# A change to a kernel

A Trainium2 kernel in raw Bass. Each change is traced through the code before it is run; then its result is given, and at the end why.

## The inputs

From the reference program:

~~~python
kernel_name = 'mk_seq_preln_d1_jaxref_r4_a006e2'
~~~

The reference program's inputs, by name, type and shape:

~~~text
L0_attn_x: float32 [2, 2048, 256]
L0_attn_wq: float32 [256, 256]
L0_attn_bq: float32 [256]
L0_attn_wk: float32 [256, 256]
L0_attn_bk: float32 [256]
L0_attn_wv: float32 [256, 256]
L0_attn_bv: float32 [256]
L0_attn_wo: float32 [256, 256]
L0_attn_bo: float32 [256]
L0_attn_w3d: float32 [3, 256]
L0_attn_b3d: float32 [3]
L0_ffn_gate_w: float32 [8, 256]
L0_ffn_gate_bias: float32 [8]
L0_ffn_w1: float32 [8, 256, 256]
L0_ffn_w3: float32 [8, 256, 256]
L0_ffn_w2: float32 [8, 256, 256]
L0_ffn_sw1: float32 [512, 256]
L0_ffn_sw3: float32 [512, 256]
L0_ffn_sw2: float32 [256, 512]
~~~

## The kernel

This version passes the check below. Parts that the changes do not touch are left out, as marked.

~~~python
import concourse.bass as bass
from concourse import mybir
from contextlib import ExitStack
P = 128
NB, S, D = 2, 2048, 256
NT = NB * S // P
TB = S // P
GT = 4
GB = TB // GT
KC = D // P
MW = D + 4
# ... lines 12 to 19 stand in the diff
NS = 512
MC = NS // P
NSLOT = NT * TOPK + NX - 1
N_CHOSEN = 21
RW = D + 6
# ... lines 25 to 32 left out
i32 = mybir.dt.int32
# ... lines 34 to 36 left out
AX = mybir.AxisListType
# ... lines 38 to 41 left out
def attention_and_experts(nc, x, wv, bv, woT, bo, w3dT, b3d, gateT, gate_bias, wT, sw13T, sw2T, out):
    x_v = x.rearrange("b (t p) d -> p (b t) d", p=P)
    out_v = out.rearrange("b (t p) d -> p (b t) d", p=P)
    xs = nc.dram_tensor("slots_in", (NSLOT * P, RW), f32, kind="Internal").ap()
    ys = nc.dram_tensor("token_out", ((TOPK * NT + NSLOT) * P, D), f32, kind="Internal").ap()
# ... lines 47 to 49 left out
    X = outer.enter_context(nc.sbuf_tensor("X", [P, NT, RW], f32))
    st1 = outer.enter_context(nc.sbuf_tensor("st1", [P, NT, 6], f32))
    with ExitStack() as ctx:
        def sb(name, shape, dt=f32):
            return ctx.enter_context(nc.sbuf_tensor(name, shape, dt))
        def sem(name):
            return ctx.enter_context(nc.semaphore(name))
        w3_raw = sb("w3_raw", [P, KC, MW - D])
        mean_of = sb("mean_of", [P, P])
        wst = sb("wst", [P, KC, 6])
        wmv = sb("wmv", [P, KC, 2])
        M_hi = sb("M_hi", [P, KC, MW], f32r)
        M_lo = sb("M_lo", [P, KC, MW], f32r)
        bv_col = sb("bv_col", [P, KC])
        bv_all = sb("bv_all", [P, KC, P])
# ... lines 65 to 71 stand in the diff
        no_row = sb("no_row", [P, NSLOT])
        one_zero = sb("one_zero", [P, TB, 2])
        st = sb("st", [P, TB, 6])
        mv = sb("mv", [P, TB, 2])
        std = sb("std", [P, TB])
        rstd = sb("rstd", [P, TB])
# ... lines 78 to 94 stand in the diff
        QT = sb("QT", [P, S], f32r)
        KTh = sb("KTh", [P, S], f32r)
        KTl = sb("KTl", [P, S], f32r)
        E = sb("E", [P, TRI])
        rden = sb("rden", [P, GT])
        with ExitStack() as first:
            def early(name, shape):
# ... lines 102 to 115 stand in the diff
        s_zero = sem("s_zero")
        s_wv = sem("s_wv")
        s_wo = sem("s_wo")
        s_w3 = sem("s_w3")
        s_bcol = sem("s_bcol")
        s_b3 = sem("s_b3")
        s_bo = sem("s_bo")
# ... lines 123 to 125 left out
        s_w3m = sem("s_w3m")
        s_w3c = sem("s_w3c")
        s_Mps = sem("s_Mps")
        s_const = sem("s_const")
        s_cps = sem("s_cps")
        s_bv = sem("s_bv")
        s_shift = sem("s_shift")
# ... lines 133 to 135 left out
        s_st = sem("s_st")
# ... lines 137 to 139 left out
        s_T = sem("s_T")
        s_xth = sem("s_xth")
        s_xtl = sem("s_xtl")
        s_vps = [sem(f"s_vps{i}") for i in range(2)]
        s_voh = sem("s_voh")
        s_pos = sem("s_pos")
# ... lines 146 to 154 stand in the diff
        s_dist = sem("s_dist")
        s_exp = sem("s_exp")
        s_eh = sem("s_eh")
        s_eh_act = sem("s_eh_act")
# ... lines 159 to 164 left out
        def off(kt):
            return sum(S - P * k for k in range(kt))
        def block_of(Q, kt):
            q0 = max(P * kt, GT * P * Q)
            w = GT * P * (Q + 1) - q0
            at = off(kt) + q0 - P * kt
            return E[:, at:at + w], q0, w
        blocks = [(Q, kt) for Q in range(GB) for kt in range(GT * Q + GT)]
        NBLK = len(blocks)
        halves = [range(0, GB // 2), range(GB // 2, GB)]
        sq_blocks = [(Q, kt) for half in halves for kt in range(GT * half[-1] + GT)
                     for Q in range(max(kt // GT, half[0]), half[-1] + 1)]
        N_HI_POOL = blocks.index((halves[1][0], 0))
# ... lines 178 to 183 stand in the diff
        @block.sync
        def _(sp):
            for b in range(NB):
                for g in range(GB):
                    n = b * GB + g
                    if b > 0:
                        sp.wait_ge(s_x[g], 16 * b)
                    sp.dma_start(X[:, n * GT:(n + 1) * GT, 0:D], x_v[:, n * GT:(n + 1) * GT, :]).then_inc(s_x[g], 16)
            sp.wait_ge(s_const, 11)
            for i in range(0, NSLOT, 9):
                w = min(9, NSLOT - i)
                sp.dma_start(xs_p[:, i:i + w, :], blank[:, :].unsqueeze(1).to_broadcast([P, w, RW]))\
                  .then_inc(s_zero, 16)
            sp.wait_ge(s_zero, 128)
            sp.dma_start(xs_p[:, :, HOME:HOME + 1], no_row[:, :].unsqueeze(2), allow_slow_non_contiguous=True)\
              .then_inc(s_zero, 16)
            sp.wait_ge(s_zero, 144)
# ... lines 201 to 207 stand in the diff
            pool.memset(one_zero[:, :, 0], 1.0).then_inc(s_const, 1)
            pool.memset(one_zero[:, :, 1], 0.0).then_inc(s_const, 1)
            pool.memset(blank[:, :], 0.0).then_inc(s_const, 1)
            pool.iota(no_row[:, :], pattern=[[P, NSLOT]], base=TOPK * NT * P, channel_multiplier=1,
                      allow_small_or_imprecise_dtypes=True).then_inc(s_const, 1)
            pool.wait_ge(s_const, 9)
            pool.memset(blank[:, FIRST:FIRST + 1], -1.0).then_inc(s_const, 1)
            pool.affine_select(out=ident[:, :], in_=ident[:, :], compare_op=ALU.not_equal, fill=1.0, base=0,
                               pattern=[[-1, P]], channel_multiplier=1).then_inc(s_const, 1)
# ... lines 217 to 224 stand in the diff
                            .then_inc(s_xc, 1)
                def diagonal(kt):
                    blk = E[:, off(kt):off(kt) + P]
                    pool.wait_ge(s_e2, b * NBLK + sq_blocks.index((kt // GT, kt)) + 1 + NQ)
                    pool.affine_select(out=blk, in_=blk, compare_op=ALU.is_ge, fill=1.0e30, base=0,
                                       pattern=[[1, P]], channel_multiplier=-1).then_inc(s_diag, 1)
                    pool.wait_ge(s_diag, 2 * (b * TB + kt) + 1)
                    pool.affine_select(out=blk, in_=blk, compare_op=ALU.not_equal, fill=0.0, base=0,
                                       pattern=[[1, P]], channel_multiplier=-1).then_inc(s_diag, 1)
                def high_part(n):
                    blk, _, w = block_of(*blocks[n])
                    pool.wait_ge(s_exp, b * NBLK + n + 1)
# ... lines 237 to 248 stand in the diff
                    diagonal(kt)
                for n in range(NE, N_HI_POOL):
                    high_part(n)
        @block.scalar
        def _(act):
            act.dma_start(wv_raw[:, :, :], wv.rearrange("(c p) n -> p c n", c=KC)).then_inc(s_wv, 16)
            act.dma_start(woT_raw[:, :, :], woT.rearrange("(c p) n -> p c n", c=KC)).then_inc(s_wo, 16)
            act.dma_start(w3_raw[:, :, 0:3], w3dT.rearrange("(c p) n -> p c n", c=KC)).then_inc(s_w3, 16)
            act.dma_start(bv_col[:, :], bv.rearrange("(c p) -> p c", c=KC), allow_slow_non_contiguous=True)\
               .then_inc(s_bcol, 16)
            act.dma_start(b3_all[:, :], b3d.rearrange("(a n) -> a n", a=1).to_broadcast([P, 3])).then_inc(s_b3, 16)
            act.dma_start(bo_all[:, :], bo.rearrange("(a n) -> a n", a=1).to_broadcast([P, D])).then_inc(s_bo, 16)
            act.wait_ge(s_const, 11)
            for b in range(NB):
                def deviation(g0, n):
                    tiles = slice(g0 * GT, (g0 + n) * GT)
                    act.wait_ge(s_mv, TB * b + (g0 + n) * GT)
                    act.activation(std[:, tiles], mv[:, tiles, 1], ACT.Sqrt, bias=eps_col[:, 0:1]).then_inc(s_std, n)
                def group_hi(g):
# ... lines 268 to 279 stand in the diff
                    if g + 1 < GB:
                        group_hi(g + 1)
                        if b == 0:
                            deviation(g + 1, 1)
                    act.wait_ge(s_rstd, b * GB + g + 1)
                    for j in range(GT):
                        t = g * GT + j
# ... lines 287 to 303 stand in the diff
                    act.wait_ge(s_eb, b * NBLK + n + 1)
                    act.activation(E_hi[:, n % NE, 0:w], blk, ACT.Copy).then_inc(s_eh_act, 1)
                rows = n = 0
# ... lines 307 to 312 stand in the diff
                    rows += GT * half[-1] + GT
                    act.wait_ge(s_dist, b * NROW + rows)
                    for Q in half:
                        for kt in range(GT * Q + GT):
                            blk = block_of(Q, kt)[0]
                            act.activation(blk, blk, ACT.Exp, scale=-SCALE).then_inc(s_exp, 1)
# ... lines 319 to 324 left out
        def _(dve):
            dve.sem_inc(s_xtl, 2 * KC)
            dve.sem_inc(s_vol, GT)
            dve.sem_inc(s_e2, NQ)
            dve.sem_inc(s_x1, 2 * GT)
            def statistics(b, t):
                if t < TB:
                    if t % GT == 0:
                        dve.wait_ge(s_x[t // GT], 16 * b + 16)
                    dve.bn_stats(st[:, t, :], tile_of(X, b * TB + t)).then_inc(s_st, 1)
                if t >= 1:
                    dve.wait_ge(s_st, b * TB + t)
                    dve.bn_aggr(mv[:, t - 1, :], st[:, t - 1, :]).then_inc(s_mv, 1)
            def first_statistics(g):
                for t in range(g * GT, g * GT + GT):
                    if t == g * GT:
                        dve.wait_ge(s_x[g], 16)
                    dve.bn_stats(st[:, t, :], tile_of(X, t)).then_inc(s_st, 1)
                for t in range(g * GT, g * GT + GT):
                    dve.wait_ge(s_st, t + 1)
                    dve.bn_aggr(mv[:, t, :], st[:, t, :]).then_inc(s_mv, 1)
            def over_std(b, g0, n):
                tiles = slice(g0 * GT, (g0 + n) * GT)
                dve.wait_ge(s_std, b * GB + g0 + n)
                dve.reciprocal(rstd[:, tiles], std[:, tiles]).then_inc(s_rstd, n)
            def group_lo(b, g):
                for c in range(KC):
                    dve.wait_ge(s_xth, KC * (b * GB + g) + c + 1)
                    dve.tensor_tensor(XT_lo[:, g % 2, c, :], T_ps[g % 2][c][:, :],
                                      XT_hi[:, g % 2, c, :].bitcast(f32), ALU.subtract).then_inc(s_xtl, 1)
            dve.wait_ge(s_const, 11)
# ... lines 356 to 362 left out
            for c in range(KC):
                dve.wait_ge(s_wmv, c + 1)
                dve.tensor_scalar(wv_raw[:, c, :], wv_raw[:, c, :], wmv[:, c, 0:1], None, ALU.subtract)\
                   .then_inc(s_wc, 1)
            first_statistics(0)
# ... lines 368 to 376 stand in the diff
            first_statistics(1)
            for c in range(KC):
                dve.wait_ge(s_chi, c + 1)
# ... lines 380 to 385 stand in the diff
                        first_statistics(g + 1)
                    if g + 1 < GB:
                        group_lo(b, g + 1)
                        if b == 0:
                            over_std(0, g + 1, 1)
                    if b == 0 and g == 0:
                        dve.wait_ge(s_b3, 16)
                    dve.wait_ge(s_rstd, b * GB + g + 1)
                    for j in range(GT):
                        t = g * GT + j
                        dve.wait_ge(s_voh, b * TB + t + 1)
                        dve.scalar_tensor_tensor(out=pos[:, t, :], in0=V_ps[j][:, D:D + 3], scalar=rstd[:, t:t + 1],
                                                 in1=b3_all[:, :], op0=ALU.mult, op1=ALU.add).then_inc(s_pos, 1)
# ... lines 399 to 465 stand in the diff
                    dve.tensor_scalar(blk, Q_ps[n % NQ][:, 0:w], 0.0, None, ALU.max).then_inc(s_e2, 1)
                def finish(Q, j):
                    t = b * TB + GT * Q + j
                    n = GT * Q + j
                    if j < GT - 1:
                        dve.wait_ge(s_acc, b * (GT - 1) * GB + (GT - 1) * Q + j + 1)
                    else:
                        dve.wait_ge(s_eb, b * NBLK + blocks.index((Q, GT * Q + j)) + 1 + NE)
                    dve.reciprocal(rden[:, j:j + 1], O_ps[Q % 2][j][:, D:D + 1]).then_inc(s_rd, 1)
                    dve.wait_ge(s_rd, b * TB + n + 1)
                    dve.wait_ge(s_xc, t + 1)
                    dve.scalar_tensor_tensor(out=tile_of(X, t), in0=O_ps[Q % 2][j][:, 0:D], scalar=rden[:, j:j + 1],
                                             in1=tile_of(X, t), op0=ALU.mult, op1=ALU.add).then_inc(s_x1, 1)
                    dve.wait_ge(s_x1, t + 1 + 2 * GT)
                    dve.bn_stats(st1[:, t, :], tile_of(X, t))
                def split_lo(n):
                    blk, _, w = block_of(*blocks[n])
# ... lines 483 to 486 left out
                    dve.tensor_tensor(E_lo[:, n % NE, 0:w], blk, E_hi[:, n % NE, 0:w].bitcast(f32),
                                      ALU.subtract).then_inc(s_el, 1)
                for n, (Q, kt) in enumerate(blocks):
                    split_lo(n)
                    if b + 1 < NB and 0 <= n - N_STAT <= TB:
                        statistics(b + 1, n - N_STAT)
                    if Q > 0 and kt < GT - 1:
                        finish(Q - 1, kt)
                        if kt == GT - 2:
                            finish(Q - 1, kt + 1)
                for j in range(GT):
                    finish(GB - 1, j)
                    if b + 1 < NB and j == 1:
                        group_lo(b + 1, 0)
                if b + 1 < NB:
                    over_std(b + 1, 0, GB)
        @block.tensor
        def _(pe):
            pe.sem_inc(s_eb, NE)
            pe.wait_ge(s_const, 11)
            def group_transpose(b, g):
                G = b * GB + g
                pe.wait_ge(s_x[g], 16 * b + 16)
                for c in range(KC):
                    pe.wait_ge(s_xtl, KC * G + c + 1)
                    for j in range(GT):
                        mm = pe.transpose(T_ps[g % 2][c][:, j * P:(j + 1) * P],
                                          X[:, G * GT + j, c * P:(c + 1) * P], ident[:, :])
                    mm.then_inc(s_T, 1)
            def values(b, g, tiles):
                G = b * GB + g
                pe.wait_ge(s_xtl, KC * G + 3 * KC)
                for j in tiles:
                    pe.wait_ge(s_vol, GT * G + j + 1)
                    tok = slice(j * P, (j + 1) * P)
                    out = V_ps[j][:, 0:MW]
                    for c in range(KC):
                        hi, lo = XT_hi[:, g % 2, c, tok], XT_lo[:, g % 2, c, tok]
                        pe.matmul(out, hi, M_hi[:, c, :], start=(c == 0), stop=False)
                        pe.matmul(out, hi, M_lo[:, c, :], start=False, stop=False)
                        mm = pe.matmul(out, lo, M_hi[:, c, :], start=False, stop=(c == KC - 1))
                    mm.then_inc(s_vps[j % 2], 1)
# ... lines 529 to 531 left out
            for ci in range(KC):
                for cd in range(KC):
                    mm = pe.matmul(M_ps[ci][:, 0:D], wv_raw[:, cd, ci * P:(ci + 1) * P], woT_raw[:, cd, :],
                                   start=(cd == 0), stop=(cd == KC - 1))
# ... lines 536 to 543 stand in the diff
                        if g + 1 < GB:
                            group_transpose(0, g + 1)
                        if g == 0:
                            pe.wait_ge(s_M, 4)
                        values(0, g, range(GT))
                    elif g == 0:
                        values(b, 0, range(2))
                        pe.wait_ge(s_x1, b * TB + 2 * GT)
                        group_transpose(b, 1)
                        values(b, 0, range(2, GT))
                    else:
# ... lines 555 to 591 stand in the diff
                        group_transpose(b + 1, 0)
                    pe.wait_ge(s_el, b * NBLK + n + 1)
                    q0 = max(kt, GT * Q)
                    for qt in range(q0, GT * Q + GT):
                        j = qt - GT * Q
                        if kt == 0:
                            pe.wait_ge(s_x1, b * TB + GT * Q + j + 1)
                        cols = slice((qt - q0) * P, (qt - q0 + 1) * P)
                        pe.matmul(O_ps[Q % 2][j][:, 0:D + 2], E_hi[:, n % NE, cols], VO[:, kt, 0:D + 2],
                                  start=(kt == 0), stop=False)
                        pe.matmul(O_ps[Q % 2][j][:, 0:D], E_hi[:, n % NE, cols], VO[:, kt, D + 2:VW],
                                  start=False, stop=False)
                        mm = pe.matmul(O_ps[Q % 2][j][:, 0:D + 2], E_lo[:, n % NE, cols], VO[:, kt, 0:D + 2],
                                       start=False, stop=(kt == qt))
                        if kt == qt and j < GT - 1:
                            mm.then_inc(s_acc, 1)
                    mm.then_inc(s_eb, 1)
    with ExitStack() as ctx:
        def sb(name, shape, dt=f32):
            return ctx.enter_context(nc.sbuf_tensor(name, shape, dt))
        def sem(name):
            return ctx.enter_context(nc.semaphore(name))
        ident = sb("ident2", [P, P])
# ... lines 615 to 644 left out
        before = sb("before", [P, P], bf16)
        ones_b = sb("ones_b", [P, P], bf16)
        one8 = sb("one8", [P, NX])
        n_i = sb("n_i", [P, NX], i32)
        n_j = sb("n_j", [P, NX], i32)
# ... lines 650 to 654 left out
        expert = sb("expert", [P, NSLOT], i32)
        def whole_and_low(name, shape):
            with nc.sbuf_tensor(name + "_raw", shape, f32) as raw:
# ... lines 658 to 663 left out
        with nc.sbuf_tensor("W_hi", [P, KC, NX, 3 * D], f32r) as W_hi:
            with nc.sbuf_tensor("W_raw", [P, KC, NX, 3 * D], f32) as W_raw:
                pass
            with nc.sbuf_tensor("W_lo", [P, KC, NX, 3 * D], f32r) as W_lo:
# ... lines 668 to 670 left out
        with ExitStack() as first:
            def early(name, shape, dt=f32):
                return first.enter_context(nc.sbuf_tensor(name, shape, dt))
            XN = early("XN2", [P, 2, GT, D])
            sg = early("sg", [P, 2, GT * P])
            lgT = sg
            h_hi = early("h_hi", [P, 2, GT * P], f32r)
            with nc.sbuf_tensor("hf", [P, 2, GT * P], f32) as hf:
                pass
            h_lo = early("h_lo", [P, 2, GT * P], f32r)
            XT_hi = early("XT2_hi", [P, 2, KC, GT * P], f32r)
            XT_lo = early("XT2_lo", [P, 2, KC, GT * P], f32r)
        XS = sb("XS", [P, 4, RW])
        XSN = sb("XSN", [P, 2, D])
# ... lines 685 to 692 left out
        bank = [ctx.enter_context(nc.psum_tensor(f"bank{i}", [P, 512], f32)) for i in range(8)]
        TL_ps, L_ps, LT_ps, C_ps = (bank[0:2], bank[2:4]), bank[4:6], bank[6:8], bank[6:8]
        gs_ps = bank[7][:, 256:256 + NX]
        T_ps, G_ps, U_ps, Z_ps = bank[0:2], bank[2:4], bank[4:6], bank[6:8]
        XT_ps, S_ps, HT_ps, Y_ps = bank[0:2], bank[2:4], bank[4:6], bank[6:8]
        s_const = sem("f_const")
# ... lines 699 to 708 left out
        s_T = sem("f_T")
# ... lines 710 to 766 left out
        def _(sp):
# ... lines 768 to 775 left out
            sp.wait_ge(s_T, N_T + KC * HALF)
# ... lines 777 to 790 left out
            for g in range(NG):
                for t in range(g * GT, g * GT + GT):
                    sp.wait_ge(s_y, t + 1)
                    sp.dma_start(out_v[:, t, :], X[:, t, 0:D]).then_inc(s_out, 16)
            sp.wait_ge(s_out, 16 * NT)
        @block.gpsimd
        def _(pool):
            def const(ins):
                ins.then_inc(s_const, 1)
# ... lines 800 to 813 left out
            pool.wait_ge(s_const, 11)
# ... lines 815 to 824 left out
            def scatter(t, k):
                pool.indirect_dma_start(out=xs,
                                        out_offset=bass.IndirectOffsetOnAxis(ap=slot[k][:, t:t + 1], axis=0),
                                        in_=X[:, t, :], in_offset=None).then_inc(s_sc[t // GT], 16)
# ... lines 829 to 839 left out
            def meta_of(i):
# ... lines 841 to 843 left out
                pool.tensor_tensor(home[:, i:i + 1], back[:, i:i + 1], row[:, HOME:HOME + 1], ALU.add).then_inc(s_meta, 1)
# ... lines 845 to 867 left out
        def _(act):
            act.sem_inc(s_ys, 2)
            act.wait_ge(s_const, 13)
            act.wait_ge(s_gate, 32)
            act.activation(gate_hi[:, :, :], gate_raw[:, :, :], ACT.Copy).then_inc(s_whi, 1)
            def logits_hi(G, v):
                for c in range(KC):
                    act.wait_ge(s_T, G * KC + c + 1)
                    act.activation(XT_hi[:, v, c, :], TL_ps[v][c][:, :], ACT.Copy).then_inc(s_xth, 1)
            def logits_copy(G, v):
                act.wait_ge(s_lps, G + 1)
                act.activation(lgT[0:NX, v, :], L_ps[v][0:NX, :], ACT.Copy).then_inc(s_lc, 1)
# ... lines 880 to 882 left out
            act.activation(std[:, :], mv[:, :, 1], ACT.Sqrt, bias=eps_col[:, 0:1]).then_inc(s_std, 1)
# ... lines 884 to 889 left out
            def group_hi(G):
                for c in range(KC):
                    act.wait_ge(s_T, N_T + KC * G + c + 1)
                    act.activation(XT_hi[:, place(G), c, :], T_ps[c][:, :], ACT.Copy).then_inc(s_xth, 1)
# ... lines 894 to 898 left out
            def chunk_hi(n):
# ... lines 900 to 902 left out
                act.activation(h_hi[:, n % 2, :], hf[:, n % 2, :], ACT.Copy).then_inc(s_hh, 1)
            def shared(groups):
                for G in groups:
                    for n in range(MC * G, MC * G + MC):
# ... lines 907 to 910 left out
                        if n < KC * NX:
                            act.activation(W_hi[:, n % KC, n // KC, :], W_raw[:, n % KC, n // KC, :],
                                           ACT.Copy).then_inc(s_wrh, 1)
# ... lines 914 to 950 left out
        def _(dve):
# ... lines 952 to 956 left out
            dve.wait_ge(s_const, 13)
# ... lines 958 to 962 left out
            def logits_lo(G, v):
                for c in range(KC):
                    dve.wait_ge(s_xth, G * KC + c + 1)
                    dve.tensor_tensor(XT_lo[:, v, c, :], TL_ps[v][c][:, :], XT_hi[:, v, c, :].bitcast(f32),
                                      ALU.subtract).then_inc(s_xtl, 1)
# ... lines 968 to 982 left out
            dve.tensor_copy(X[:, :, MEAN], mv[:, :, 0]).then_inc(s_cols, 1)
# ... lines 984 to 999 left out
            step = [0]
            def done(ins):
                step[0] += 1
                ins.then_inc(s_r, 1)
                dve.wait_ge(s_r, step[0])
# ... lines 1005 to 1152 left out
        def _(pe):
# ... lines 1154 to 1158 left out
            def logits_transpose(G, v):
                for c in range(KC):
                    pe.wait_ge(s_xtl, G * KC + c + 1)
                    for j in range(GT):
                        mm = pe.transpose(TL_ps[v][c][:, j * P:(j + 1) * P], X[:, G * GT + j, c * P:(c + 1) * P],
                                          ident[:, :])
                    mm.then_inc(s_T, 1)
            def logits(G, v):
# ... lines 1167 to 1170 left out
                for c in range(KC):
                    mm = three(L_ps[v][0:NX, :], gate_hi[:, c, :], gate_lo[:, c, :], XT_hi[:, v, c, :],
                               XT_lo[:, v, c, :], c == 0, c == KC - 1)
                mm.then_inc(s_lps, 1)
            def turn_logits(v):
                for j in range(GT):
                    mm = pe.transpose(LT_ps[v][:, j * NX:(j + 1) * NX], lgT[0:NX, v, j * P:(j + 1) * P],
# ... lines 1178 to 1182 left out
            for c in range(KC):
                mm = pe.matmul(gs_ps, ones_f[:, :], gate_raw[:, c, :], start=(c == 0), stop=(c == KC - 1))
# ... lines 1185 to 1196 left out
            def group_transpose(G):
                pe.wait_ge(s_xn, N_XN + GT * G + GT)
                for c in range(KC):
                    pe.wait_ge(s_xtl, N_XTL + KC * (G - 1) + c + 1)
                    for j in range(GT):
                        mm = pe.transpose(T_ps[c][:, j * P:(j + 1) * P], XN[:, place(G), j, c * P:(c + 1) * P],
                                          ident[:, :])
                    mm.then_inc(s_T, 1)
            def products(n):
# ... lines 1206 to 1209 left out
                for w, bk, s_ready in ((0, G_ps, s_g), (NS, U_ps, s_u)):
                    rows = slice(w + m * P, w + (m + 1) * P)
                    for c in range(KC):
                        mm = three(bk[n % 2][:, :], sw13_hi[:, c, rows], sw13_lo[:, c, rows],
                                   XT_hi[:, place(G), c, :], XT_lo[:, place(G), c, :], c == 0, c == KC - 1)
                    mm.then_inc(s_ready, 1)
            def outputs(n):
                G, m = n // MC, n % MC
                pe.wait_ge(s_hl, n + 1)
                for j in range(GT):
# ... lines 1220 to 1222 left out
                    mm = three(Z_ps[j // 2][:, (j % 2) * D:(j % 2 + 1) * D], h_hi[:, n % 2, tok],
# ... lines 1224 to 1256 left out
            def transpose_tokens(i, v, slot4, k4):
                pe.wait_ge(s_sn, i + 1)
                pe.wait_ge(s_xsl, i + 1)
                for c in range(KC):
                    mm = pe.transpose(XT_ps[v][:, c * P:(c + 1) * P], XSN[:, i % 2, c * P:(c + 1) * P], ident[:, :])
                mm.then_inc(s_xsT, 1)
            def gate_up(i, v, q):
# ... lines 1264 to 1266 left out
                for c in range(KC):
                    mm = three(S_ps[v][:, :], XST_hi[:, v, c, :], XST_lo[:, v, c, :], w[c][0], w[c][1],
                               c == 0, c == KC - 1)
                mm.then_inc(s_s1, 1)
            def transpose_hidden(i, v):
                pe.wait_ge(s_hr, i + 3)
                pe.wait_ge(s_hTl, i + 1)
                for c in range(KC):
                    mm = pe.transpose(HT_ps[v][:, c * P:(c + 1) * P], hr[:, v, c * P:(c + 1) * P], ident[:, :])
                mm.then_inc(s_hT, 1)
            def down(i, v, q):
# ... lines 1278 to 1280 left out
                for c in range(KC):
                    mm = three(Y_ps[v][:, 0:D], hT_hi[:, v, c, :], hT_lo[:, v, c, :], w[c][0], w[c][1],
# ... lines 1283 to 1322 left out
~~~

## The check

Each version is built for the chip and then run in the instruction-level simulator with its race detector on. The run must end, and the outputs must be finite and agree with the reference within bounds. A version can fail by a data race, a semaphore race, a deadlock, NaN or inf, wrong values, a read of memory that it has not written, or a refusal by the build. The simulator fills memory that was never written with NaN and refuses most reads of bytes that still belong to an earlier tile.

## Change 1, to the kernel above

~~~diff
--- before.py
+++ after.py
@@ -12,8 +12,11 @@
 VW = 2 * D + 2
 TRI = sum(S - P * k for k in range(TB))
 KR = 32
+NR = 2 * KR
+ONE_Q, ONE_K = 27, 29
 NQ = 4
-N_FQ, N_FKH, N_POS = 30, 34, 45
+N_H, N_LH, N_LL, N_FQ, N_POS = 2, 4, 7, 14, 15
+N_ACT = 11
 NE = 8
 NG = NT // GT
 NX, TOPK = 8, 2
@@ -65,7 +68,10 @@
         bo_all = sb("bo_all", [P, D])
         b3_all = sb("b3_all", [P, 3])
         shift = sb("shift", [P, D])
-        one_f = sb("one_f", [1, P])
+        w3_sq = sb("w3_sq", [P, KC, 3])
+        reach = sb("reach", [P, 3])
+        most = sb("most", [P, 2])
+        part = sb("part", [P, 2])
         ident = sb("ident", [P, P])
         eps_col = sb("eps_col", [P, 1])
         blank = sb("blank", [P, RW])
@@ -78,17 +84,15 @@
         VO = sb("VO", [P, TB, VW], f32r)
         pos = sb("pos", [P, TB, 3])
         pmax = sb("pmax", [P, 1])
-        pmax_row = sb("pmax_row", [1, 1])
         pbits = sb("pbits", [P, 1], i32)
         magic = sb("magic", [P, 1])
         hsum = sb("hsum", [P, TB, 3])
-        h = sb("h", [P, TB, 3])
         l = sb("l", [P, TB, 3])
-        lh = sb("lh", [P, TB, 3], f32r)
+        terms = sb("terms", [P, TB, 9])
         t3 = sb("t3", [P, TB, 3])
         t3b = sb("t3b", [P, TB, 3])
-        nrm = sb("nrm", [P, 2, TB])
-        nrm_hi = sb("nrm_hi", [P, 2, TB], f32r)
+        nrm = sb("nrm", [P, TB, 2])
+        nrm2 = sb("nrm2", [P, TB, 2, 2])
         with ExitStack() as first:
             XT_hi = first.enter_context(nc.sbuf_tensor("XT_hi", [P, 2, KC, GT * P], f32r))
             XT_lo = first.enter_context(nc.sbuf_tensor("XT_lo", [P, 2, KC, GT * P], f32r))
@@ -102,14 +106,16 @@
                 return first.enter_context(nc.sbuf_tensor(name, shape, f32))
             wv_raw = early("wv_raw", [P, KC, D])
             woT_raw = early("woT_raw", [P, KC, D])
-            FQ = early("FQ", [P, TB, P])
-            FKh = early("FKh", [P, TB, P])
-            FKl = early("FKl", [P, TB, P])
+            FQ = early("FQ", [P, TB, 2, KR])
+            FK = early("FK", [P, TB, 2, KR])
         E_hi = sb("E_hi", [P, NE, 512], f32r)
         E_lo = sb("E_lo", [P, NE, 512], f32r)
         bank = [ctx.enter_context(nc.psum_tensor(f"a_bank{i}", [P, 512], f32)) for i in range(8)]
         T_ps, V_ps = (bank[0:2], bank[6:8]), bank[2:6]
-        M_ps, c_ps, w3_ps, turn_ps, spread_ps = bank[2:4], bank[4], bank[5], bank[0], bank[1]
+        M_ps = bank[2:4]
+        c_ps = [bank[4 + k][:, 264:264 + P] for k in range(2)]
+        w3_ps, reach_ps = bank[5][:, 400:403], bank[5][:, 404:407]
+        F_ps = bank[4:8]
         O_ps = (bank[0:4], bank[4:8])
         Q_ps = bank[0:4]
         s_x = [sem(f"s_x_group{g}") for g in range(GB)]
@@ -146,9 +152,15 @@
         s_vol = sem("s_vol")
         s_fz = sem("s_fz")
         s_f = sem("s_f")
-        s_pt = sem("s_pt")
+        s_w3q = sem("s_w3q")
+        s_rps = sem("s_rps")
+        s_reach = sem("s_reach")
+        s_part = sem("s_part")
+        s_magic = sem("s_magic")
+        s_fka = sem("s_fka")
         s_ft = sem("s_ft")
         s_fr = sem("s_fr")
+        s_frd = sem("s_frd")
         s_q = sem("s_q")
         s_e2 = sem("s_e2")
         s_diag = sem("s_diag")
@@ -178,6 +190,13 @@
         AHEAD = 3
         N_STAT = NBLK - 6 - TB
         NROW = sum(GT * half[-1] + GT for half in halves)
+        TURNS = [("Q", 0), ("K", 0), ("Q", 1), ("K", 1), ("Q", 2), ("Q", 3), ("K", 2), ("K", 3)]
+        N_FIRST = 3
+        LOW_BY_DVE = 1
+        def copied_by_act(n):
+            return sum((2 if kind == "K" else 1) - (m == LOW_BY_DVE) for m, (kind, _) in enumerate(TURNS[:n]))
+        def columns(g):
+            return slice(g * GT * P, (g + 1) * GT * P)
         def row_of(half, kt):
             q0, q1 = max(P * kt, GT * P * half[0]), GT * P * (half[-1] + 1)
             return E[:, off(kt) + q0 - P * kt:off(kt) + q1 - P * kt]
@@ -201,7 +220,7 @@
         @block.gpsimd
         def _(pool):
             pool.memset(ident[:, :], 0.0).then_inc(s_const, 1)
-            pool.memset(one_f[:, :], 1.0).then_inc(s_const, 1)
+            pool.memset(part[:, :], 0.0).then_inc(s_const, 1)
             pool.memset(eps_col[:, :], EPS).then_inc(s_const, 1)
             pool.memset(mean_of[:, :], 1.0 / D).then_inc(s_const, 1)
             pool.memset(w3_raw[:, :, 3:MW - D], 0.0).then_inc(s_const, 1)
@@ -217,8 +236,15 @@
             for b in range(NB):
                 if b > 0:
                     pool.wait_ge(s_eb, b * NBLK + NE)
-                for F in (FQ, FKh, FKl):
-                    pool.memset(F[:, :, :], 0.0).then_inc(s_fz, 1)
+                for F, at in ((FQ, ONE_Q), (FK, ONE_K)):
+                    pool.memset(F[:, :, :, :], 0.0).then_inc(s_fz, 1)
+                    pool.wait_ge(s_fz, 4 * b + (2 if F is FQ else 4) - 1)
+                    pool.memset(F[:, :, :, at:at + 2], 1.0).then_inc(s_fz, 1)
+                if b == 0:
+                    pool.wait_ge(s_fz, 4)
+                    pool.memset(part[0:KR, 0:1], 1.0).then_inc(s_part, 1)
+                    pool.memset(part[KR:NR, 1:2], 1.0).then_inc(s_part, 1)
+                    pool.wait_ge(s_part, 2)
                 def add_shift(tiles):
                     for t in tiles:
                         pool.tensor_tensor(tile_of(X, b * TB + t), tile_of(X, b * TB + t), shift[:, :], ALU.add)\
@@ -237,12 +263,13 @@
                     pool.wait_ge(s_eb, b * NBLK + n + 1)
                     pool.tensor_copy(E_hi[:, n % NE, 0:w], blk).then_inc(s_eh, 1)
                 half = GT * len(halves[0])
-                pool.wait_ge(s_f, N_POS * (b + 1))
-                pool.wait_ge(s_shift, 1)
-                add_shift(range(TB - GT))
+                pool.wait_ge(s_shift, 2)
+                pool.wait_ge(s_st, TB * (b + 1))
+                for g in range(GB):
+                    pool.wait_ge(s_T, KC * ((b * GB + g) + 1))
+                    add_shift(range(g * GT, g * GT + GT))
                 for kt in range(half):
                     diagonal(kt)
-                add_shift(range(TB - GT, TB))
                 for n in range(NE):
                     high_part(n)
                 for kt in range(half, TB):
@@ -268,12 +295,19 @@
                     for c in range(KC):
                         act.wait_ge(s_T, KC * (b * GB + g) + c + 1)
                         act.activation(XT_hi[:, g % 2, c, :], T_ps[g % 2][c][:, :], ACT.Copy).then_inc(s_xth, 1)
+                if b == 0:
+                    act.wait_ge(s_bcol, 16)
+                    for c in range(KC):
+                        act.activation(bv_all[:, c, :], bv_col[:, c:c + 1].to_broadcast([P, P]), ACT.Copy)\
+                           .then_inc(s_bv, 1)
                 group_hi(0)
                 if b == 0:
                     deviation(0, 1)
                     for c in range(KC):
                         act.wait_ge(s_Mps, c + 1)
                         act.activation(M_hi[:, c, 0:D], M_ps[c][:, 0:D], ACT.Copy).then_inc(s_chi, 1)
+                    act.wait_ge(s_rps, 1)
+                    act.activation(reach[:, :], reach_ps, ACT.Sqrt, scale=float(D * D)).then_inc(s_reach, 1)
                 else:
                     deviation(0, GB)
                 for g in range(GB):
@@ -287,17 +321,33 @@
                         act.wait_ge(s_vps[j % 2], 2 * (b * GB + g) + j // 2 + 1)
                         act.activation(VO[:, t, 0:D], V_ps[j][:, 0:D], ACT.Copy, scale=rstd[:, t:t + 1])\
                            .then_inc(s_voh, 1)
-                if b == 0:
-                    act.wait_ge(s_bcol, 16)
-                    for c in range(KC):
-                        act.activation(bv_all[:, c, :], bv_col[:, c:c + 1].to_broadcast([P, P]), ACT.Copy)\
-                           .then_inc(s_bv, 1)
-                for k, dst in enumerate((QT, KTh, KTl)):
-                    for g in range(GB):
-                        n = GB * k + g
-                        act.wait_ge(s_ft, 3 * GB * b + n + 1)
-                        act.activation(dst[:, g * 512:(g + 1) * 512], Q_ps[n % 4][:, :], ACT.Copy)\
-                           .then_inc(s_fr, 1)
+                def key_terms(at, n, src):
+                    act.activation(FK[:, :, 1, at:at + 3 * n].rearrange("p t (a c) -> p t a c", a=n),
+                                   terms[:, :, src:src + 3].unsqueeze(2).to_broadcast([P, TB, n, 3]),
+                                   ACT.Copy, scale=-2.0).then_inc(s_fka, 1)
+                act.wait_ge(s_fz, 4 * (b + 1))
+                act.wait_ge(s_f, N_POS * b + N_H)
+                act.activation(FK[:, :, 0, 0:3], terms[:, :, 0:3], ACT.Copy, scale=-2.0).then_inc(s_fka, 1)
+                act.activation(FQ[:, :, 0, 0:3], terms[:, :, 0:3], ACT.Copy).then_inc(s_fka, 1)
+                key_terms(3, 2, 0)
+                act.wait_ge(s_f, N_POS * b + N_LH)
+                key_terms(9, 3, 3)
+                act.wait_ge(s_f, N_POS * b + N_LL)
+                key_terms(18, 3, 6)
+                act.wait_ge(s_part, 2)
+                def turn_out(n):
+                    kind, g = TURNS[n]
+                    act.wait_ge(s_ft, len(TURNS) * b + n + 1)
+                    if kind == "Q":
+                        act.activation(QT[0:NR, columns(g)], F_ps[n % 4][0:NR, :], ACT.Copy).then_inc(s_fr, 1)
+                    else:
+                        act.activation(KTh[0:NR, columns(g)], F_ps[n % 4][0:NR, :], ACT.Copy,
+                                       scale=part[0:NR, 0:1]).then_inc(s_fr, 1)
+                        if n != LOW_BY_DVE:
+                            act.activation(KTl[0:NR, columns(g)], F_ps[n % 4][0:NR, :], ACT.Copy,
+                                           scale=part[0:NR, 1:2]).then_inc(s_fr, 1)
+                for n in range(N_FIRST):
+                    turn_out(n)
                 def high_part(n):
                     blk, _, w = block_of(*blocks[n])
                     act.wait_ge(s_exp, b * NBLK + n + 1)
@@ -307,6 +357,8 @@
                 for half in halves:
                     for kt in range(GT * half[-1] + GT):
                         row = row_of(half, kt)
+                        if rows == 0 and N_FIRST + kt < len(TURNS):
+                            turn_out(N_FIRST + kt)
                         act.wait_ge(s_e2, b * NBLK + sq_blocks.index((half[-1], kt)) + 1 + NQ)
                         act.wait_ge(s_diag, 2 * (b * TB + kt) + 2)
                         act.activation(row, row, ACT.Sqrt).then_inc(s_dist, 1)
@@ -368,9 +420,10 @@
             group_lo(0, 0)
             dve.wait_ge(s_w3m, 1)
             dve.tensor_tensor(w3_raw[:, :, 0:3], w3_raw[:, :, 0:3],
-                              w3_ps[:, 0:3].unsqueeze(1).to_broadcast([P, KC, 3]), ALU.subtract).then_inc(s_w3c, 1)
+                              w3_ps.unsqueeze(1).to_broadcast([P, KC, 3]), ALU.subtract).then_inc(s_w3c, 1)
             dve.wait_ge(s_w3c, 1)
             dve.tensor_copy(M_hi[:, :, D:MW], w3_raw[:, :, :]).then_inc(s_w3c, 1)
+            dve.tensor_tensor(w3_sq[:, :, :], w3_raw[:, :, 0:3], w3_raw[:, :, 0:3], ALU.mult).then_inc(s_w3q, 1)
             dve.wait_ge(s_w3c, 2)
             dve.tensor_tensor(M_lo[:, :, D:MW], w3_raw[:, :, :], M_hi[:, :, D:MW].bitcast(f32), ALU.subtract)\
                .then_inc(s_M, 1)
@@ -380,6 +433,26 @@
                 dve.tensor_tensor(M_lo[:, c, 0:D], M_ps[c][:, 0:D], M_hi[:, c, 0:D].bitcast(f32), ALU.subtract)\
                    .then_inc(s_M, 1)
             over_std(0, 0, 1)
+            def scale_of_positions():
+                dve.wait_ge(s_reach, 1)
+                dve.wait_ge(s_b3, 16)
+                dve.tensor_reduce(most[:, 0:1], reach[:, :], AX.X, ALU.max).then_inc(s_magic, 1)
+                dve.tensor_reduce(most[:, 1:2], b3_all[:, :], AX.X, ALU.max, apply_absolute_value=True)\
+                   .then_inc(s_magic, 1)
+                dve.wait_ge(s_magic, 2)
+                dve.tensor_tensor(pmax[:, :], most[:, 0:1], most[:, 1:2], ALU.add).then_inc(s_magic, 1)
+                dve.wait_ge(s_magic, 3)
+                dve.tensor_scalar(pbits[:, :], pmax[:, :].bitcast(i32), 0x7F800000, None, ALU.bitwise_and)\
+                   .then_inc(s_magic, 1)
+                dve.wait_ge(s_magic, 4)
+                dve.tensor_scalar(magic[:, :], pbits[:, :].bitcast(f32), 1.5 * 2.0 ** 14, None, ALU.mult)\
+                   .then_inc(s_magic, 1)
+            def shift_row():
+                dve.wait_ge(s_cps, 1)
+                dve.wait_ge(s_bo, 16)
+                for k in range(2):
+                    dve.tensor_tensor(shift[:, k * P:(k + 1) * P], c_ps[k], bo_all[:, k * P:(k + 1) * P],
+                                      ALU.add).then_inc(s_shift, 1)
             for b in range(NB):
                 for g in range(GB):
                     if b == 0 and 1 < g + 1 < GB:
@@ -399,67 +472,58 @@
                         dve.scalar_tensor_tensor(out=VO[:, t, D + 2:VW], in0=V_ps[j][:, 0:D], scalar=rstd[:, t:t + 1],
                                                  in1=VO[:, t, 0:D].bitcast(f32), op0=ALU.mult,
                                                  op1=ALU.subtract).then_inc(s_vol, 1)
+                    if b == 0 and g == 1:
+                        shift_row()
+                    if b == 0 and g == 2:
+                        scale_of_positions()
                 step = [0]
                 def put(ins):
                     step[0] += 1
                     ins.then_inc(s_f, 1)
-                def done(ins):
-                    put(ins)
-                    dve.wait_ge(s_f, N_POS * b + step[0])
+                def after(n):
+                    dve.wait_ge(s_f, N_POS * b + n)
                 dve.wait_ge(s_pos, TB * b + TB)
-                put(dve.tensor_reduce(pmax[:, :], pos[:, :, :].rearrange("p t c -> p (t c)"), AX.X, ALU.max,
-                                      apply_absolute_value=True))
-                dve.wait_ge(s_pt, 2 * b + 1)
-                put(dve.tensor_reduce(pmax_row[:, :], turn_ps[0:1, 0:P], AX.X, ALU.max))
-                dve.wait_ge(s_pt, 2 * b + 2)
-                done(dve.tensor_copy(pmax[:, :], spread_ps[:, 0:1]))
-                done(dve.tensor_scalar(pbits[:, :], pmax[:, :].bitcast(i32), 0x7F800000, None, ALU.bitwise_and))
-                done(dve.tensor_scalar(magic[:, :], pbits[:, :].bitcast(f32), 1.5 * 2.0 ** 14, None, ALU.mult))
-                done(dve.tensor_scalar(hsum[:, :, :], pos[:, :, :], magic[:, 0:1], None, ALU.add))
-                done(dve.tensor_scalar(h[:, :, :], hsum[:, :, :], magic[:, 0:1], None, ALU.subtract))
-                done(dve.tensor_tensor(l[:, :, :], pos[:, :, :], h[:, :, :], ALU.subtract))
-                put(dve.tensor_copy(lh[:, :, :], l[:, :, :]))
-                put(dve.tensor_tensor(t3[:, :, :], h[:, :, :], h[:, :, :], ALU.mult))
-                done(dve.scalar_tensor_tensor(out=t3b[:, :, :], in0=h[:, :, :], scalar=2.0, in1=l[:, :, :],
-                                              op0=ALU.mult, op1=ALU.add))
-                put(dve.tensor_reduce(nrm[:, 0, :], t3[:, :, :], AX.X, ALU.add))
-                done(dve.tensor_tensor(t3b[:, :, :], t3b[:, :, :], l[:, :, :], ALU.mult))
-                done(dve.tensor_reduce(nrm[:, 1, :], t3b[:, :, :], AX.X, ALU.add))
-                done(dve.tensor_copy(nrm_hi[:, :, :], nrm[:, :, :]))
-                dve.wait_ge(s_fz, 3 * (b + 1))
-                lhf = lh[:, :, :].bitcast(f32)
-                ll = FQ[:, :, KR + 3:KR + 6]
-                put(dve.tensor_tensor(ll, l[:, :, :], lhf, ALU.subtract))
-                n_ll = step[0]
-                def norms(k, F, at):
-                    put(dve.tensor_copy(F[:, :, at], nrm_hi[:, k, :].bitcast(f32)))
-                    put(dve.tensor_tensor(F[:, :, at + 1], nrm[:, k, :], nrm_hi[:, k, :].bitcast(f32), ALU.subtract))
-                put(dve.tensor_copy(FQ[:, :, 0:3], h[:, :, :]))
-                put(dve.memset(FQ[:, :, 3:5], 1.0))
-                put(dve.memset(FQ[:, :, KR + 24:KR + 26], 1.0))
-                norms(0, FQ, 5)
-                norms(1, FQ, KR + 26)
-                for k, src in ((0, lhf), (6, h[:, :, :]), (9, h[:, :, :]), (12, lhf), (15, lhf)):
-                    put(dve.tensor_copy(FQ[:, :, KR + k:KR + k + 3], src))
-                dve.wait_ge(s_f, N_POS * b + n_ll)
-                for k in (18, 21):
-                    put(dve.tensor_copy(FQ[:, :, KR + k:KR + k + 3], ll))
+                dve.wait_ge(s_magic, 5)
+                dve.wait_ge(s_fka, 5 * b)
+                put(dve.tensor_scalar(hsum[:, :, :], pos[:, :, :], magic[:, 0:1], None, ALU.add))
+                after(1)
+                h, lh, ll = (terms[:, :, k:k + 3] for k in (0, 3, 6))
+                put(dve.tensor_scalar(h, hsum[:, :, :], magic[:, 0:1], None, ALU.subtract))
+                assert step[0] == N_H
+                after(2)
+                put(dve.tensor_tensor(l[:, :, :], pos[:, :, :], h, ALU.subtract))
+                after(3)
+                put(dve.tensor_copy(lh.bitcast(f32r), l[:, :, :]))
+                assert step[0] == N_LH
+                put(dve.tensor_tensor(t3[:, :, :], h, h, ALU.mult))
+                put(dve.scalar_tensor_tensor(out=t3b[:, :, :], in0=h, scalar=2.0, in1=l[:, :, :],
+                                             op0=ALU.mult, op1=ALU.add))
+                after(4)
+                put(dve.tensor_tensor(ll, l[:, :, :], lh, ALU.subtract))
+                assert step[0] == N_LL
+                after(5)
+                put(dve.tensor_reduce(nrm[:, :, 0], t3[:, :, :], AX.X, ALU.add))
+                after(6)
+                put(dve.tensor_tensor(t3b[:, :, :], t3b[:, :, :], l[:, :, :], ALU.mult))
+                after(9)
+                put(dve.tensor_reduce(nrm[:, :, 1], t3b[:, :, :], AX.X, ALU.add))
+                dve.wait_ge(s_fz, 4 * (b + 1))
+                after(7)
+                put(dve.tensor_copy(FQ[:, :, 1, 0:27].rearrange("p t (a c) -> p t a c", a=3),
+                                    terms[:, :, :].unsqueeze(2).to_broadcast([P, TB, 3, 9])))
+                after(10)
+                put(dve.tensor_copy(nrm2[:, :, :, 0].bitcast(f32r), nrm[:, :, :]))
+                after(12)
+                put(dve.tensor_tensor(nrm2[:, :, :, 1], nrm[:, :, :], nrm2[:, :, :, 0], ALU.subtract))
+                after(13)
+                put(dve.tensor_copy(FQ[:, :, :, ONE_K:ONE_K + 2], nrm2[:, :, :, :]))
                 assert step[0] == N_FQ
-                put(dve.memset(FKh[:, :, 5:7], 1.0))
-                norms(0, FKh, 3)
-                put(dve.tensor_scalar(FKh[:, :, 0:3], h[:, :, :], -2.0, None, ALU.mult))
-                assert step[0] == N_FKH
-                put(dve.memset(FKl[:, :, KR + 26:KR + 28], 1.0))
-                norms(1, FKl, KR + 24)
-                for k, src in ((0, h[:, :, :]), (3, h[:, :, :]), (6, lhf), (12, lhf), (18, lhf)):
-                    put(dve.tensor_scalar(FKl[:, :, KR + k:KR + k + 3], src, -2.0, None, ALU.mult))
-                for k in (9, 15, 21):
-                    put(dve.tensor_scalar(FKl[:, :, KR + k:KR + k + 3], ll, -2.0, None, ALU.mult))
+                put(dve.tensor_copy(FK[:, :, :, ONE_Q:ONE_Q + 2], nrm2[:, :, :, :]))
                 assert step[0] == N_POS
-                if b == 0:
-                    dve.wait_ge(s_cps, 1)
-                    dve.wait_ge(s_bo, 16)
-                    dve.tensor_tensor(shift[:, :], c_ps[:, 0:D], bo_all[:, :], ALU.add).then_inc(s_shift, 1)
+                dve.wait_ge(s_part, 2)
+                dve.wait_ge(s_ft, len(TURNS) * b + LOW_BY_DVE + 1)
+                dve.tensor_scalar(KTl[0:NR, columns(TURNS[LOW_BY_DVE][1])], F_ps[LOW_BY_DVE % 4][0:NR, :],
+                                  part[0:NR, 1:2], None, ALU.mult).then_inc(s_frd, 1)
                 for n, (Q, kt) in enumerate(sq_blocks):
                     blk, _, w = block_of(Q, kt)
                     dve.wait_ge(s_q, b * NBLK + n + 1)
@@ -536,8 +600,18 @@
                 mm.then_inc(s_Mps, 1)
             pe.wait_ge(s_w3, 16)
             for c in range(KC):
-                mm = pe.matmul(w3_ps[:, 0:3], mean_of[:, :], w3_raw[:, c, 0:3], start=(c == 0), stop=(c == KC - 1))
+                mm = pe.matmul(w3_ps, mean_of[:, :], w3_raw[:, c, 0:3], start=(c == 0), stop=(c == KC - 1))
             mm.then_inc(s_w3m, 1)
+            pe.wait_ge(s_bv, KC)
+            for k in range(2):
+                for cd in range(KC):
+                    mm = pe.matmul(c_ps[k], bv_all[:, cd, :], woT_raw[:, cd, k * P:(k + 1) * P],
+                                   start=(cd == 0), stop=(cd == KC - 1))
+            mm.then_inc(s_cps, 1)
+            pe.wait_ge(s_w3q, 1)
+            for c in range(KC):
+                mm = pe.matmul(reach_ps, mean_of[:, :], w3_sq[:, c, :], start=(c == 0), stop=(c == KC - 1))
+            mm.then_inc(s_rps, 1)
             for b in range(NB):
                 for g in range(GB):
                     if b == 0:
@@ -555,37 +629,38 @@
                         if g + 1 < GB:
                             group_transpose(b, g + 1)
                         values(b, g, range(GT))
-                pe.wait_ge(s_f, N_POS * b + 1)
                 pe.wait_ge(s_vol, GT * GB * b + GT * GB + GT)
-                pe.transpose(turn_ps[0:1, 0:P], pmax[:, :], ident[:, :]).then_inc(s_pt, 1)
-                pe.wait_ge(s_f, N_POS * b + 2)
-                pe.matmul(spread_ps[:, 0:1], one_f[:, :], pmax_row[:, :], start=True, stop=True).then_inc(s_pt, 1)
-                if b == 0:
-                    pe.wait_ge(s_bv, KC)
-                    for cd in range(KC):
-                        mm = pe.matmul(c_ps[:, 0:D], bv_all[:, cd, :], woT_raw[:, cd, :],
-                                       start=(cd == 0), stop=(cd == KC - 1))
-                    mm.then_inc(s_cps, 1)
-                for k, (F, ready) in enumerate(((FQ, N_FQ), (FKh, N_FKH), (FKl, N_POS))):
-                    pe.wait_ge(s_f, N_POS * b + ready)
-                    for g in range(GB):
-                        n = GB * k + g
-                        if n >= 4:
-                            pe.wait_ge(s_fr, 3 * GB * b + n - 3)
-                        for j in range(GT):
-                            mm = pe.transpose(Q_ps[n % 4][:, j * P:(j + 1) * P], F[:, g * GT + j, :],
-                                              ident[:, :])
-                        mm.then_inc(s_ft, 1)
-                pe.wait_ge(s_fr, 3 * GB * b + 3 * GB)
+                pe.wait_ge(s_shift, 2)
+                pe.wait_ge(s_reach, 1)
+                def copied(n):
+                    pe.wait_ge(s_fr, N_ACT * b + copied_by_act(n))
+                    pe.wait_ge(s_frd, b + (n > LOW_BY_DVE))
+                def turn(n):
+                    kind, g = TURNS[n]
+                    pe.wait_ge(s_f, N_POS * b + (N_FQ if kind == "Q" else N_POS))
+                    pe.wait_ge(s_fka, 5 * b + 5)
+                    if n >= 4:
+                        copied(n - 3)
+                    F = FQ if kind == "Q" else FK
+                    for j in range(GT):
+                        mm = pe.transpose(F_ps[n % 4][0:NR, j * P:(j + 1) * P],
+                                          F[:, g * GT + j, :, :].rearrange("p a n -> p (a n)"), ident[:, :])
+                    mm.then_inc(s_ft, 1)
+                for n in range(N_FIRST):
+                    turn(n)
+                first = len(halves[0])
+                need = {(0, 0): 2, (1, 0): 3, (1, GT): 4, (2, 0): 6, (2, 2 * GT): 7, (3, 3 * GT): 8}
                 for n, (Q, kt) in enumerate(sq_blocks):
+                    if (Q, kt) in need:
+                        copied(need[Q, kt])
                     _, q0, w = block_of(Q, kt)
                     pe.wait_ge(s_e2, b * NBLK + n + 1)
                     key = slice(kt * P, (kt + 1) * P)
-                    pe.matmul(Q_ps[n % NQ][:, 0:w], KTh[:, key], QT[:, q0:q0 + w], start=True, stop=False)
-                    pe.matmul(Q_ps[n % NQ][:, 0:w], KTl[:, key], QT[:, q0:q0 + w], start=False, stop=True)\
+                    pe.matmul(Q_ps[n % NQ][:, 0:w], KTh[0:NR, key], QT[0:NR, q0:q0 + w], start=True, stop=False)
+                    pe.matmul(Q_ps[n % NQ][:, 0:w], KTl[0:NR, key], QT[0:NR, q0:q0 + w], start=False, stop=True)\
                       .then_inc(s_q, 1)
-                if b == 0:
-                    pe.wait_ge(s_shift, 1)
+                    if Q == first - 1 and N_FIRST + kt < len(TURNS):
+                        turn(N_FIRST + kt)
                 for n, (Q, kt) in enumerate(blocks):
                     if b + 1 < NB and n == NBLK - 1:
                         pe.wait_ge(s_x1, b * TB + 2 * GT + GT * (GB - 1))
~~~

### Trace

1. Hunks in order.
- Constants: NR=64, ONE_Q=27, ONE_K=29, N_ACT=11, new N_* steps.
- Buffers: `w3_sq`, `reach`, `most`, `part`, `terms`, `nrm2` in. `one_f`, `pmax_row`, `h`, `lh`, `nrm_hi` out. FQ and FK become [P,16,2,32].
- PSUM: `c_ps` in banks 4 and 5, columns 264:392. `w3_ps` and `reach_ps` in bank 5 at 400:403 and 404:407. `F_ps` is banks 4 to 7.
- Semaphores: `s_pt` out; s_w3q, s_rps, s_reach, s_part, s_magic, s_fka, s_frd in. TURNS schedules eight turns.
- Pool: fills with ones, `part`, earlier `add_shift`.
- ACT: early bv_all, `reach`, key terms, `turn_out`.
- DVE: w3_sq, scale, shift, shorter position chain, one KTl copy.
- PE: early c_ps and reach, 64-column turns, turns inside the sq loop.

2. Start-up waits: can they cycle? PE sends s_w3m, waits `s_bv, KC`, sends s_cps, then waits `s_w3q, 1`. ACT makes bv_all before `group_hi(0)`, needing only s_bcol. DVE reaches w3_sq after `group_lo(0, 0)`, which needs the group-0 transposes. Those are not in the printed loop for b=0, which starts at g+1; the deciding lines 529-531 are left out, while the old DVE order had the same need before s_M. ACT then waits s_Mps and s_rps, both sent by PE before its values loop. No cycle appears.

3. Pool fills. For b=0 the FQ memset makes s_fz 1, its wait is 2-1=1, ones make 2. The FK memset makes 3, wait 3, ones make 4. For b=1 the waits are 5 and 7, the total 8. `part` is zeroed before `s_const, 9`; its halves 0:32 and 32:64 are then set in separate columns, and s_part reaches 2. Both readers wait on 2. The b=1 fill starts after `s_eb >= NBLK + NE`; s_eb starts at NE, so every b=0 block has finished with the E_hi bytes that overlay FQ/FK.

4. DVE count. hsum 1, h 2, l 3, lh 4, t3 5, t3b 6, ll 7, nrm0 8, t3b 9, nrm1 10, FQ terms 11, nrm2 high 12, low 13, FQ norms 14, FK norms 15. These meet 2, 4, 7, 14, 15. Reads after writes: ll after(4), nrm0 after(5), t3b product after(6), nrm1 after(9), FQ terms after(7), nrm2 after(10), low after(12), norms after(13). In b=1 `terms` is overwritten after `s_fka, 5 * b`; ACT sends 2+3=5 per batch, so its old reads are done.

5. Does the product still give the squared distance? In half 0, FQ 0:3 is h and FK 0:3 is -2h. In half 1, FQ 0:27 is [h,lh,ll] three times. FK 3:9 is h,h; 9:18 is lh three times; 18:27 is ll three times. The pairs are lh·h, ll·h, then all three against lh and against ll; h·h is absent there because FK 0:3 stays zero, and half 0 carries it. FQ 27:29 is ones against FK norms; FQ 29:31 is norms against FK ones, in each half. `nrm2[P,TB,half,part]` matches. Column 31 is zero on both sides. KTh keeps rows 0:32 through `part[:,0]` and KTl rows 32:64 through `part[:,1]`; together they are the full sum.

6. Magnitude bound: reach_ps is sum(w²)/D. Sqrt with scale D·D gives sqrt(D)·norm(w), which bounds a normalised row's dot product; adding max|b3| bounds pos. pmax lies in [2^e, 2^(e+1)), and magic 1.5·2^(14+e) has ulp 2^(e-9), so h holds about ten bits and its squares sum exactly. The bound is looser than the measured maximum by a few bits, so l grows, but lh and ll both remain in the product. The error is raised slightly; nothing points past the bounds.

7. Turns. copied_by_act over the eight: 1,1,1,2,1,1,2,2, cumulative 1,2,3,5,6,7,9,11, matching N_ACT. PE does turns 0 to 2, then turn 3+kt after (1,kt) for kt 0..4. ACT does `turn_out(3 + kt)` ahead of row kt while rows is 0. The sq block (0,0) needs Q0,K0: copied(2). (1,0) needs Q1: 3. (1,4) needs K1: 4, whose turn was issued after (1,0). (2,0) needs Q2 and later Q3: 6. (2,8) needs K2: 7. (3,12) needs K3: 8. Turn 4 reuses bank 4 after copied(1), turn 5 bank 5 after copied(2), which includes s_frd; turn 7 after copied(4).

8. Can turns deadlock with rows? At kt=1 ACT has finished row 0, needing e2 and diagonal 0. Pool's diagonals now follow all `add_shift`, which need s_shift (DVE, after g=1), s_st and s_T, all produced before PE's turns. DVE waits s_ft 2 for its KTl copy, then serves s_q. PE's turn 4 needs only copied(1). Turn 7 follows (1,4), needing copied(4), which ACT gave before row 0. It progresses.

9. Bank lifetimes. F_ps covers V_ps[2:4] and T_ps[1]: PE waits full s_vol first, and values waited s_xtl. It also waits `s_shift, 2` and `s_reach, 1`, so c_ps and reach_ps are spent. In b=1, O_ps[1] was finished before `group_transpose(b, 1)`. Q_ps in banks 0..3 uses banks whose V and T readers are done. O_ps[1] over F_ps comes after s_exp, and ACT exps follow every turn_out. The E_hi overlay of FQ/FK is covered by the same chain.

10. Do c_ps data survive `values`? V_ps writes columns 0:260, c_ps 264:392. A start clears bits over the bank, not data, as the Trainium skill's PSUM page states. Bytes are disjoint.

11. Bank collision question. `shift_row` reads banks 4 and 5 after g=1. PE's values(0,2), j=2 needs s_vol 11 and s_xtl 10, already met, so it may write bank 4 while DVE reads c_ps[0]. Likewise c_ps[1] may be written in bank 5 while DVE reads w3_ps, and nothing printed orders values j=3 against ACT's reach read. The PSUM page calls this PSUM_COLLISION on the chip. The bytes never overlap, so this fails only if the detector judges whole banks. The passing layout puts `gs_ps` at columns 256 of bank 7 beside LT_ps and C_ps, which leans toward byte judgement, though its ordering lines are left out.

12. Pool's earlier `add_shift`: X of group g is written after s_T KC·(G+1), so the transposes have read it, and after s_st 16(b+1), so all bn_stats have. `finish` waits `s_xc, t + 1`. Closed.

13. Operands: ACT broadcasts have three free dims, scale pointers are [64,1] at partition 0, Pool touches no PSUM, and the f32r inputs are written as f32r.

14. Weighing: counts, algebra and overlays close. The riskiest new access is the c_ps read beside values(0,2); its bytes are closed by columns 264:392 against `V_ps[j][:, 0:MW]`, and its bank is not closed. A pass is expected, with a bank conflict as the main alternative.

Verdict before the run: it passes the check (chance of passing: 69 in 100).

### Result

The version failed with a data race.

~~~text
PsumBankConflict: PSUM bank conflict (core 0): DVE READ(a_bank5) and the earlier PE WRITE(a_bank5) both use PSUM bank 5, partitions 0-31, and nothing orders them: the earlier instruction is PE instruction #18 and engine DVE is only synchronized with PE instructions through #14.
Prior Instruction I-1936 :  PE Matmult out=[dt.float32@a_bank5_set+264:[[512, 128], [1, 128]]] in=[dt.float32@woT_raw_set+384:[[512, 128], [1, 128]], dt.float32@bv_all_set+128:[[256, 128], [1, 128]]] start_tensor_calc=False stop_tensor_calc=True tile_size=(128, 128) tile_position=(0, 0)  update:S[s_cps]++1
Current Instruction I-1040 : DVE TensorTensor wait:S[s_w3m]>=1 out=[dt.float32@w3_raw_set:[[8, 128], [4, 2], [1, 3]]] in=[dt.float32@w3_raw_set:[[8, 128], [4, 2], [1, 3]], dt.float32@a_bank5_set+400:[[512, 128], [0, 2], [1, 3]]] op=AluOpType.subtract  update:S[s_w3c]++1
~~~

## Trying a fix

Step 11 found it: PE #18, the last `c_ps[1]` matmul, shares bank 5 with the DVE read of `w3_ps`, synced through #14. PE must wait on `s_w3c`, then `s_reach` and `s_shift` before values; DVE's turn-1 read must follow ACT's through `s_fr`.

~~~diff
--- before.py
+++ after.py
@@ -523,4 +523,5 @@
                 dve.wait_ge(s_part, 2)
                 dve.wait_ge(s_ft, len(TURNS) * b + LOW_BY_DVE + 1)
+                dve.wait_ge(s_fr, N_ACT * b + copied_by_act(LOW_BY_DVE + 1))
                 dve.tensor_scalar(KTl[0:NR, columns(TURNS[LOW_BY_DVE][1])], F_ps[LOW_BY_DVE % 4][0:NR, :],
                                   part[0:NR, 1:2], None, ALU.mult).then_inc(s_frd, 1)
@@ -604,4 +605,5 @@
             mm.then_inc(s_w3m, 1)
             pe.wait_ge(s_bv, KC)
+            pe.wait_ge(s_w3c, 1)
             for k in range(2):
                 for cd in range(KC):
@@ -620,4 +622,7 @@
                         if g == 0:
                             pe.wait_ge(s_M, 4)
+                            pe.wait_ge(s_reach, 1)
+                        if g == 2:
+                            pe.wait_ge(s_shift, 2)
                         values(0, g, range(GT))
                     elif g == 0:
~~~

Each shared bank now has a wait between its two engines: the `w3_ps` read before `c_ps`, the reach read before values(0, 0), the shift reads before values(0, 2), and ACT before DVE on turn 1 at `s_fr` 2 or 13. None of the awaited instructions needs the PE work held back, so no cycle appears. The main risk is a second fault in the new position or turn code, which this early stop has hidden. Chance of passing: 77 in 100.

The patched version passed the check.

The pass confirms that the four waits together remove the reported fault without a deadlock; the patched version was not run on a chip. No run tested the `s_reach`, `s_shift` and `s_fr` waits alone. The patch cures the fault but gives up overlap: `c_ps[0]` in bank 4 also waits, `values(0, 0)` waits for `s_reach` before j=3 needs it, and DVE's turn-1 copy follows ACT's `KTh` copy.

## Why change 1 failed

Between different engines, PSUM is ordered by bank and quadrant, not by byte; the rule comes from the PSUM page and the message. In the original kernel `c_ps` was bank 4 and `w3_ps` bank 5, so the two never met.

A chip would be harmed when the accesses overlap. The page measured a TensorE write against a VectorE read at disjoint columns as PSUM_COLLISION, with colliding reads mostly wrong.

The trace in hindsight. Step 11 went wrong in its weighing. It found the pair and cited PSUM_COLLISION, then allowed that the detector might judge bytes. The only support was the `gs_ps` layout, whose ordering lines it had not seen. The check fails any data race, and the skill page says to guard by bank × quadrant, so the pair already decided the case.

Step 10 answered only whether the data survive, not who may access the bank. Step 14 then ranked an unordered bank access below a pass, and took the `c_ps` read beside `values(0, 2)` for the riskiest access, while the run stopped earlier, on the `w3_ps` read against `c_ps[1]`.

Step 11's two other suspicions also hold on the printed lines of the failing version, though no run reported them: `shift_row` against `values(0, 2)`, and ACT's `reach_ps` read against `values` with j=3. In the patched version PE waits `s_shift` and `s_reach` first.

Step 7 counted the copies of turn 1 but not its readers. ACT and DVE both read bank 5 after `s_ft`, unordered, and the page counts two reads as a collision too. No run reported this pair either.

To carry over. When a change brings accesses of different engines into one PSUM bank, list every access to that bank by each engine, reads included, and require that waits, direct or through other instructions, order any two that touch the same quadrant from different engines, whatever the columns. An unordered pair found this way is a failure, not a doubt.
